# A change to a kernel

A Trainium2 kernel in raw Bass. Each change is traced through the code before it is run; then its result is given, and at the end why.

## The inputs

The reference program's inputs, by name, type and shape:

~~~text
dense_ctx: float32 [512, 16]
ids: int32 [512, 27]
tbl_0: float32 [1000, 128]
tbl_1: float32 [1250, 128]
tbl_2: float32 [1000, 128]
tbl_3: float32 [1250, 128]
tbl_4: float32 [125000, 128]
tbl_5: float32 [1250, 128]
tbl_6: float32 [1250, 128]
tbl_7: float32 [12500, 128]
tbl_8: float32 [12500, 128]
tbl_9: float32 [1000, 128]
tbl_10: float32 [12500, 128]
tbl_11: float32 [1000, 128]
tbl_12: float32 [1250, 128]
tbl_13: float32 [1250, 128]
tbl_14: float32 [1000, 128]
tbl_15: float32 [1250, 128]
tbl_16: float32 [12500, 128]
tbl_17: float32 [1250, 128]
tbl_18: float32 [12500, 128]
tbl_19: float32 [12500, 128]
tbl_20: float32 [1250, 128]
tbl_21: float32 [1000, 128]
tbl_22: float32 [1250, 128]
tbl_23: float32 [1250, 128]
tbl_24: float32 [1000, 128]
tbl_25: float32 [12500, 128]
tbl_26: float32 [1000, 128]
W_top1: float32 [367, 512]
b_top1: float32 [512]
W_top2: float32 [512, 256]
b_top2: float32 [256]
W_top3: float32 [256, 1]
~~~

## The kernel

This version passes the check below.

~~~python
import concourse.bass as bass
from concourse import mybir
from contextlib import ExitStack
FP32 = mybir.dt.float32
FP32R = mybir.dt.float32r
INT32 = mybir.dt.int32
ALU = mybir.AluOpType
ACT = mybir.ActivationFunctionType
P = 128
B = 512
D = 128
F = 27
FP = 32
NCTX = 16
NPAIR = F * (F - 1) // 2
H1, H2 = 512, 256
J1, J2 = H1 // P, H2 // P
CH = B // P
NS = 4
NQ = P // NS
GB = 2
GF = 4
N_PICK = 8
IDS_PARTS = [(0, 1), (1, 3), (3, N_PICK)]
RING = 15
SPLITS = 3
ROW_CHUNKS = 3
ACT_HOT = 2
KT = 4
REPEATED = range(3, 6)
SLOTS = [
    (9, range(0, 8, 2), range(19, 23)),
    (10, range(7, 11), range(23, 27)),
    (19, range(12, 20, 2), range(0, 4)),
    (16, range(11, 19, 2), range(6, 10))]
ROWS = [F + len(REPEATED)] * 3 + [F]
FR = ROWS[0]
M_GRAM = 32 * (NS - 1) + FR
def position(row):
    return row if row < F else REPEATED[row - F]
def pair_places():
    places = {}
    for g, (split, left, right) in enumerate(SLOTS):
        for t in range(KT):
            for row in range(ROWS[g]):
                m, n = position(row), (left if row < split else right)[t]
                if m != n:
                    places.setdefault((min(m, n), max(m, n)), (32 * g + row, t))
    assert len(places) == NPAIR
    return places
PAIR_AT = pair_places()
CTX_ROWS = 32 - ROWS[3]
CTX_AT = [(row, min(CTX_ROWS, NCTX - row), 96 + ROWS[3], row // CTX_ROWS) for row in range(0, NCTX, CTX_ROWS)]
def plan_features(rows):
    order = sorted(range(F), key=lambda f: (rows[f], f))
    return sorted(order[:N_PICK]) + sorted(order[N_PICK:])
GATHER_POS = range(N_PICK, F)
GROUPS = [range(a, min(a + GF, F)) for a in range(N_PICK, F, GF)]
GRAMS_OF_CHUNK = 4
STEP_Q = NQ // GRAMS_OF_CHUNK
BANK_Q = STEP_Q // GB
BANK_COLS = BANK_Q * NS * F
assert BANK_COLS <= 512
def turns(chunk, first=0, end=len(GROUPS)):
    return [("turn", chunk, k) for k in range(first, end)]
def grams(chunk, first=0, end=GRAMS_OF_CHUNK):
    return [("gram", chunk * GRAMS_OF_CHUNK + i) for i in range(first, end)]
def layer(n, chunk):
    return [(f"layer{n}", chunk)]
def weave(*runs):
    return [step for run in runs for step in run]
def picks(first, end):
    return [("pick", i) for i in range(first, end)]
STEPS = weave(
    picks(0, 4), turns(0, 0, 1), picks(4, 5), turns(0, 1, 2), picks(5, 6), turns(0, 2, 3), picks(6, 7), turns(0, 3, 4),
    picks(7, N_PICK), turns(0, 4),
    grams(0, 0, 2), turns(1, 0, 1), grams(0, 2, 3), turns(1, 1, 3), grams(0, 3, 4), turns(1, 3),
    grams(1, 0, 2), turns(2, 0, 1), grams(1, 2, 3), layer(1, 0), turns(2, 1, 2), grams(1, 3), layer(2, 0), turns(2, 2, 3),
    layer(3, 0), layer(1, 1), turns(2, 3, 4), layer(2, 1), turns(2, 4), layer(3, 1),
    grams(2, 0, 2), turns(3, 0, 1), grams(2, 2, 3), turns(3, 1, 2), grams(2, 3), turns(3, 2, 3),
    layer(1, 2), turns(3, 3, 4), layer(2, 2), layer(3, 2), turns(3, 4),
    grams(3), layer(1, 3), layer(2, 3), layer(3, 3))
FILLS = [s for s in STEPS if s[0] in ("pick", "turn")]
def on_act(step):
    return step[0] == "pick" or step[2] % 2 == 1
def evicted(step):
    return sum(1 for s in FILLS[:FILLS.index(step) + 1] if on_act(s) == on_act(step))
def turned_at(step):
    return sum(1 for s in FILLS[:FILLS.index(step) + 1] if s[0] == "turn")
def build(nc, ids, ids_t, tables, feature, ctx_t, w1, b1, w2, b2, w3, out):
    with ExitStack() as stack:
        def sbuf(name, shape, dt=FP32):
            return stack.enter_context(nc.sbuf_tensor(name, shape, dt))
        def psum(name, shape):
            return stack.enter_context(nc.psum_tensor(name, shape, FP32))
        def sem(name):
            return stack.enter_context(nc.semaphore(name))
        picked = [tables[feature[pos]] for pos in range(N_PICK)]
        blocks = [-(-t.shape[0] // P) for t in picked]
        parts = [t.shape[0] // b for t, b in zip(picked, blocks)]
        assert all(p * b == t.shape[0] for p, b, t in zip(parts, blocks, picked))
        first_block = [sum(blocks[:i]) for i in range(N_PICK + 1)]
        max_blocks = max(blocks)
        spread = P - 16
        idx = sbuf("idx", [P, CH, F], INT32)
        ids_all = sbuf("ids_all", [P, N_PICK, B], INT32)
        row_of = {b: sbuf(f"row_of_{b}", [P, b]) for b in sorted(set(blocks))}
        minus_row = {b: sbuf(f"minus_row_{b}", [P, b]) for b in sorted(set(blocks))}
        table = sbuf("table", [P, 2, max_blocks, D])
        table_hi = sbuf("table_hi", [P, SPLITS, max_blocks, D], FP32R)
        table_lo = sbuf("table_lo", [P, SPLITS, max_blocks, D], FP32R)
        hot = sbuf("hot", [P, RING, B], FP32R)
        distance = sbuf("distance", [P, ACT_HOT, B])
        ident = sbuf("ident", [P, P])
        rows = sbuf("rows", [P, ROW_CHUNKS, len(GATHER_POS), D])
        emb = sbuf("emb", [P, CH, NQ, NS, FP])
        z = sbuf("z", [P, KT, B])
        w1s = sbuf("w1s", [P, KT, H1])
        w2s = sbuf("w2s", [P, J1, H2])
        w3s = sbuf("w3s", [P, J2])
        b1s = sbuf("b1s", [P, J1])
        b2s = sbuf("b2s", [P, J2])
        h1 = sbuf("h1", [P, 2, J1, P])
        h2 = sbuf("h2", [P, 2, J2, P])
        y = sbuf("y", [1, B])
        turn_bank = [psum(f"turn_bank_{i}", [P, GF, P]) for i in range(2)]
        gram = psum("gram", [P, 2 * GB, 512])
        hidden = [psum(f"hidden_{i}", [P, 4, P]) for i in range(2)]
        ids_in = sem("ids_in")
        ids_all_in = [sem(f"ids_all_in_{part}") for part in range(len(IDS_PARTS))]
        table_in = [sem(f"table_in_{i}") for i in range(2)]
        gathered = [[sem(f"gathered_{c}_{k}") for k in range(len(GROUPS))] for c in range(CH)]
        rows_numbered = sem("rows_numbered")
        rows_negated = sem("rows_negated")
        ident_zeroed = sem("ident_zeroed")
        ident_made = sem("ident_made")
        emb_zeroed = sem("emb_zeroed")
        repeated = sem("repeated")
        z_zeroed = sem("z_zeroed")
        z_based = [sem(f"z_based_{e}") for e in ("dve", "act")]
        hi_written = sem("hi_written")
        lo_written = sem("lo_written")
        hot_dve = sem("hot_dve")
        hot_act = sem("hot_act")
        distance_written = sem("distance_written")
        hot_used = sem("hot_used")
        weights_in = sem("weights_in")
        turned = sem("turned")
        emb_act = sem("emb_act")
        emb_dve = sem("emb_dve")
        gram_done = sem("gram_done")
        z_dve = sem("z_dve")
        z_act = sem("z_act")
        l1_done = sem("l1_done")
        h1_written = sem("h1_written")
        l2_done = sem("l2_done")
        h2_written = sem("h2_written")
        l3_done = sem("l3_done")
        y_written = sem("y_written")
        out_stored = sem("out_stored")
        n_weight_dmas = 5 + len(CTX_AT)
        block = stack.enter_context(nc.Block())
        def ids_part(i):
            return next(k for k, (a, e) in enumerate(IDS_PARTS) if a <= i < e)
        def act_blocks(i):
            return range(blocks[i] - ACT_HOT, blocks[i])
        def hot_slot(i, k):
            return (first_block[i] + k) % RING
        def evict_turn(engine, copy, step):
            _, c, k = step
            group = GROUPS[k]
            engine.wait_ge(turned, turned_at(step))
            return copy(emb[:, c, :, :, group[0]:group[-1] + 1],
                        turn_bank[FILLS.index(step) % 2][:, 0:len(group), :].rearrange("p f (s q) -> p q s f", s=NS))
        def evict_gram(engine, copy, based, i, quadrants):
            c, part = divmod(i, GRAMS_OF_CHUNK)
            bank, col = (i % 2) * GB, c * P + part * STEP_Q
            def move(s, g, rows, columns):
                src = gram[32 * s:32 * s + rows, bank:bank + GB, 0:BANK_COLS].rearrange(
                    "p k (q s n) -> p k q s n", q=BANK_Q, s=NS)[:, :, :, s, columns[0]:columns[-1] + 1:columns.step]
                dst = z[32 * g:32 * g + rows, :, col + s * NQ:col + s * NQ + STEP_Q]
                return copy(dst.rearrange("p t (k q) -> p k q t", k=GB), src)
            for s in quadrants:
                for g, (_, _, right) in enumerate(SLOTS):
                    last = move(s, g, ROWS[g], right)
            last.then_inc(based, 1)
            engine.wait_ge(based, i + 1)
            for s in quadrants:
                for g, (split, left, _) in enumerate(SLOTS):
                    last = move(s, g, split, left)
            return last
        @block.sync
        def _(sp):
            def load_table(i):
                if i >= 2:
                    sp.wait_ge(lo_written, i - 1)
                view = picked[i].rearrange("(p b) d -> p b d", b=blocks[i])
                for a, e in ((0, spread), (spread, parts[i])):
                    sp.dma_start(table[a:e, i % 2, 0:blocks[i], :], view[a:e, :, :]).then_inc(table_in[i % 2], 16)
            def load_ids(part):
                a, e = IDS_PARTS[part]
                sp.dma_start(ids_all[:, a:e, :].rearrange("p i b -> p (i b)"),
                             ids_t[0:1, a * B:e * B].to_broadcast([P, (e - a) * B])).then_inc(ids_all_in[part], 16)
            sp.dma_start(idx[:, :, :], ids.rearrange("(c p) f -> p c f", p=P)).then_inc(ids_in, 16)
            load_ids(0)
            load_table(0)
            load_ids(1)
            load_table(1)
            load_ids(2)
            for i in range(2, N_PICK):
                load_table(i)
            sp.dma_start(w1s[:, :, :], w1).then_inc(weights_in, 16)
            sp.dma_start(w2s[:, :, :], w2.rearrange("(t p) n -> p t n", p=P)).then_inc(weights_in, 16)
            sp.dma_start(w3s[:, :], w3).then_inc(weights_in, 16)
            sp.dma_start(b1s[:, :], b1).then_inc(weights_in, 16)
            sp.dma_start(b2s[:, :], b2).then_inc(weights_in, 16)
            sp.wait_ge(z_zeroed, 1)
            for row, k, part, t in CTX_AT:
                sp.dma_start(z[part:part + k, t, :], ctx_t[row:row + k, :]).then_inc(weights_in, 16)
            sp.wait_ge(y_written, CH)
            sp.dma_start(out, y[:, :]).then_inc(out_stored, 16)
            sp.wait_ge(out_stored, 16)
        @block.gpsimd
        def _(pool):
            for b in row_of:
                nc.gpsimd.iota(row_of[b][:, :], pattern=[[1, b]], base=0, channel_multiplier=b,
                               allow_small_or_imprecise_dtypes=True).then_inc(rows_numbered, 1)
            nc.gpsimd.memset(ident[:, :], 0.0).then_inc(ident_zeroed, 1)
            pool.wait_ge(ident_zeroed, 1)
            nc.gpsimd.affine_select(out=ident[:, :], in_=ident[:, :], compare_op=ALU.not_equal, fill=1.0,
                                    base=0, pattern=[[-1, P]], channel_multiplier=1).then_inc(ident_made, 1)
            nc.gpsimd.memset(z[:, :, :], 0.0).then_inc(z_zeroed, 1)
            pool.wait_ge(ids_in, 16)
            for c in range(CH):
                for k, group in enumerate(GROUPS):
                    if c >= ROW_CHUNKS:
                        pool.wait_ge(turned, turned_at(("turn", c - ROW_CHUNKS, k)))
                    for pos in group:
                        f = feature[pos]
                        pool.indirect_dma_start(
                            out=rows[:, c % ROW_CHUNKS, pos - N_PICK, :], out_offset=None, in_=tables[f][:, :],
                            in_offset=bass.IndirectOffsetOnAxis(ap=idx[:, c, f:f + 1], axis=0),
                        ).then_inc(gathered[c][k], 16)
        @block.vector
        def _(dve):
            def make_hot(i):
                dve.wait_ge(ids_all_in[ids_part(i)], 16)
                n = parts[i]
                for k in range(blocks[i]):
                    if k in act_blocks(i):
                        continue
                    if first_block[i] + k >= RING:
                        dve.wait_ge(hot_used, first_block[i] + k - RING + 1)
                    nc.vector.tensor_scalar(hot[0:n, hot_slot(i, k), :], ids_all[0:n, i, :],
                                            row_of[blocks[i]][0:n, k:k + 1], None, ALU.is_equal).then_inc(hot_dve, 1)
            def split_low(i):
                n = parts[i]
                dve.wait_ge(hi_written, i + 1)
                if i >= SPLITS:
                    dve.wait_ge(hot_used, first_block[i - SPLITS + 1])
                nc.vector.tensor_tensor(table_lo[0:n, i % SPLITS, 0:blocks[i], :], table[0:n, i % 2, 0:blocks[i], :],
                                        table_hi[0:n, i % SPLITS, 0:blocks[i], :].bitcast(FP32),
                                        ALU.subtract).then_inc(lo_written, 1)
            def repeat(c):
                if c == 0:
                    dve.wait_ge(emb_act, evicted(("pick", REPEATED[-1])))
                nc.vector.tensor_copy(emb[:, c, :, :, F:FR],
                                      emb[:, c, :, :, REPEATED[0]:REPEATED[-1] + 1]).then_inc(repeated, 1)
            nc.vector.memset(emb[:, :, :, :, FR:FP].rearrange("p c q s f -> p (c q s) f"), 0.0).then_inc(emb_zeroed, 1)
            dve.wait_ge(rows_numbered, len(row_of))
            make_hot(0)
            split_low(0)
            split_low(1)
            for step in STEPS:
                if step[0] == "pick":
                    i = step[1]
                    if i + 1 < N_PICK:
                        make_hot(i + 1)
                    if i + 2 < N_PICK:
                        split_low(i + 2)
                    if i == N_PICK - 1:
                        repeat(0)
                elif step[0] == "turn" and not on_act(step):
                    evict_turn(dve, nc.vector.tensor_copy, step).then_inc(emb_dve, 1)
                elif step[0] == "gram":
                    if step[1] == 0:
                        dve.wait_ge(z_zeroed, 1)
                    dve.wait_ge(gram_done, step[1] + 1)
                    evict_gram(dve, nc.vector.tensor_copy, z_based[0], step[1], (0, 1)).then_inc(z_dve, 1)
                    c, part = divmod(step[1], GRAMS_OF_CHUNK)
                    if part == 0 and c + 1 < CH:
                        repeat(c + 1)
        @block.scalar
        def _(act):
            def split_high(i):
                n = parts[i]
                act.wait_ge(table_in[i % 2], 32 * (i // 2 + 1))
                if i >= SPLITS:
                    act.wait_ge(hot_used, first_block[i - SPLITS + 1])
                nc.scalar.copy(table_hi[0:n, i % SPLITS, 0:blocks[i], :], table[0:n, i % 2, 0:blocks[i], :]).then_inc(
                    hi_written, 1)
            def make_hot(i):
                n = parts[i]
                act.wait_ge(ids_all_in[ids_part(i)], 16)
                for d, k in enumerate(act_blocks(i)):
                    if i >= 1:
                        act.wait_ge(hot_act, ACT_HOT * (i - 1) + d + 1)
                    nc.scalar.activation(distance[0:n, d, :], ids_all[0:n, i, :], ACT.Abs,
                                         bias=minus_row[blocks[i]][0:n, k:k + 1]).then_inc(distance_written, 1)
                for d, k in enumerate(act_blocks(i)):
                    if first_block[i] + k >= RING:
                        act.wait_ge(hot_used, first_block[i] + k - RING + 1)
                    act.wait_ge(distance_written, ACT_HOT * i + d + 1)
                    nc.scalar.activation(hot[0:n, hot_slot(i, k), :], distance[0:n, d, :], ACT.Relu,
                                         bias=1.0, scale=-1.0).then_inc(hot_act, 1)
            act.wait_ge(rows_numbered, len(row_of))
            for b in row_of:
                nc.scalar.mul(minus_row[b][:, :], row_of[b][:, :], -1.0).then_inc(rows_negated, 1)
            split_high(0)
            act.wait_ge(rows_negated, len(row_of))
            make_hot(0)
            split_high(1)
            for step in STEPS:
                if step[0] == "pick":
                    i = step[1]
                    fill = FILLS.index(step)
                    if i + 1 < N_PICK:
                        make_hot(i + 1)
                    act.wait_ge(hot_used, first_block[i + 1])
                    nc.scalar.copy(
                        emb[:, :, :, :, i],
                        turn_bank[fill % 2][:, :, :].rearrange("p c (s q) -> p c q s", s=NS)).then_inc(emb_act, 1)
                    if i + 2 < N_PICK:
                        split_high(i + 2)
                elif step[0] == "turn" and on_act(step):
                    evict_turn(act, nc.scalar.copy, step).then_inc(emb_act, 1)
                elif step[0] == "gram":
                    if step[1] == 0:
                        act.wait_ge(z_zeroed, 1)
                    act.wait_ge(gram_done, step[1] + 1)
                    evict_gram(act, nc.scalar.copy, z_based[1], step[1], (2, 3)).then_inc(z_act, 1)
                elif step[0] == "layer1":
                    c = step[1]
                    if c == 0:
                        act.wait_ge(weights_in, 16 * n_weight_dmas)
                    for j in range(J1):
                        if j % 2 == 0:
                            act.wait_ge(l1_done, 2 * c + j // 2 + 1)
                        last = nc.scalar.activation(h1[:, c % 2, j, :], hidden[j // 2][:, j % 2, :], ACT.Relu,
                                                    bias=b1s[:, j:j + 1])
                    last.then_inc(h1_written, 1)
                elif step[0] == "layer2":
                    c = step[1]
                    for j in range(J2):
                        act.wait_ge(l2_done, 2 * c + j + 1)
                        last = nc.scalar.activation(h2[:, c % 2, j, :], hidden[j][:, 2, :], ACT.Relu,
                                                    bias=b2s[:, j:j + 1])
                    last.then_inc(h2_written, 1)
                elif step[0] == "layer3":
                    c = step[1]
                    act.wait_ge(l3_done, c + 1)
                    nc.scalar.copy(y[:, c * P:(c + 1) * P], hidden[0][0:1, 3, :]).then_inc(y_written, 1)
        @block.tensor
        def _(pe):
            def wait_bank(fill):
                if fill >= 2:
                    before = FILLS[fill - 2]
                    pe.wait_ge(emb_act if on_act(before) else emb_dve, evicted(before))
            pe.wait_ge(ident_made, 1)
            for step in STEPS:
                if step[0] == "pick":
                    i = step[1]
                    fill = FILLS.index(step)
                    wait_bank(fill)
                    pe.wait_ge(hi_written, i + 1)
                    n = parts[i]
                    bank = turn_bank[fill % 2][:, :, :].rearrange("p c s -> p (c s)")
                    dve_blocks = blocks[i] - ACT_HOT
                    for k in range(blocks[i]):
                        if k in act_blocks(i):
                            pe.wait_ge(hot_act, ACT_HOT * i + k - dve_blocks + 1)
                        else:
                            pe.wait_ge(hot_dve, first_block[i] - ACT_HOT * i + k + 1)
                        nc.tensor.matmul(bank, table_hi[0:n, i % SPLITS, k, :], hot[0:n, hot_slot(i, k), :],
                                         start=(k == 0), stop=False)
                    pe.wait_ge(lo_written, i + 1)
                    for k in range(blocks[i]):
                        last = nc.tensor.matmul(bank, table_lo[0:n, i % SPLITS, k, :], hot[0:n, hot_slot(i, k), :],
                                                start=False, stop=(k == blocks[i] - 1))
                        last.then_inc(hot_used, 1)
                elif step[0] == "turn":
                    _, c, k = step
                    group = GROUPS[k]
                    fill = FILLS.index(step)
                    wait_bank(fill)
                    pe.wait_ge(gathered[c][k], 16 * len(group))
                    for pos in group:
                        last = nc.tensor.transpose(turn_bank[fill % 2][:, pos - group[0], :],
                                                   rows[:, c % ROW_CHUNKS, pos - N_PICK, :], ident[:, :])
                    last.then_inc(turned, 1)
                elif step[0] == "gram":
                    i = step[1]
                    c, part = divmod(i, GRAMS_OF_CHUNK)
                    if i == 0:
                        pe.wait_ge(emb_zeroed, 1)
                    if i >= 2:
                        pe.wait_ge(z_dve, i - 1)
                        pe.wait_ge(z_act, i - 1)
                    if part == 0:
                        pe.wait_ge(repeated, c + 1)
                        own = [s for s in FILLS if s[0] == "pick" or s[1] == c]
                        pe.wait_ge(emb_act, max(evicted(s) for s in own if on_act(s)))
                        pe.wait_ge(emb_dve, max(evicted(s) for s in own if not on_act(s)))
                    for k in range(GB):
                        for qq in range(BANK_Q):
                            q = part * STEP_Q + k * BANK_Q + qq
                            last = nc.tensor.matmul(
                                gram[0:M_GRAM, (i % 2) * GB + k, qq * NS * F:(qq + 1) * NS * F],
                                emb[:, c, q, :, :].rearrange("p s f -> p (s f)")[:, 0:M_GRAM],
                                emb[:, c, q, :, 0:F], start=True, stop=True)
                    last.then_inc(gram_done, 1)
                elif step[0] == "layer1":
                    c = step[1]
                    cols = slice(c * P, (c + 1) * P)
                    if c == 0:
                        pe.wait_ge(weights_in, 16 * n_weight_dmas)
                    else:
                        pe.wait_ge(y_written, c)
                    pe.wait_ge(z_dve, GRAMS_OF_CHUNK * (c + 1))
                    pe.wait_ge(z_act, GRAMS_OF_CHUNK * (c + 1))
                    for j in range(J1):
                        for t in range(KT):
                            last = nc.tensor.matmul(hidden[j // 2][:, j % 2, :], w1s[:, t, j * P:(j + 1) * P],
                                                    z[:, t, cols], start=(t == 0), stop=(t == KT - 1))
                        if j % 2 == 1:
                            last.then_inc(l1_done, 1)
                elif step[0] == "layer2":
                    c = step[1]
                    pe.wait_ge(h1_written, c + 1)
                    for j in range(J2):
                        for t in range(J1):
                            last = nc.tensor.matmul(hidden[j][:, 2, :], w2s[:, t, j * P:(j + 1) * P],
                                                    h1[:, c % 2, t, :], start=(t == 0), stop=(t == J1 - 1))
                        last.then_inc(l2_done, 1)
                elif step[0] == "layer3":
                    c = step[1]
                    pe.wait_ge(h2_written, c + 1)
                    for t in range(J2):
                        last = nc.tensor.matmul(hidden[0][0:1, 3, :], w3s[:, t:t + 1],
                                                h2[:, c % 2, t, :], start=(t == 0), stop=(t == J2 - 1))
                    last.then_inc(l3_done, 1)
def kernel(**inputs):
    import numpy as _np
    import concourse.bacc as _bacc
    from concourse import mybir as _mybir
    from concourse.bass_utils import run_bass_kernel_spmd as _run
    nc = _bacc.Bacc("TRN2", target_bir_lowering=False, num_devices=1)
    arrays = {}
    def dram(name, a):
        a = _np.ascontiguousarray(a)
        arrays[f"in_{name}_dram"] = a
        return nc.dram_tensor(f"in_{name}_dram", a.shape, _mybir.dt.from_np(a.dtype), kind="ExternalInput").ap()
    ids = dram("ids", inputs["ids"])
    tables = [dram(f"tbl_{f}", inputs[f"tbl_{f}"]) for f in range(F)]
    feature = plan_features([t.shape[0] for t in tables])
    ids_t = dram("ids_t", _np.asarray(inputs["ids"]).T[[feature[pos] for pos in range(N_PICK)]].reshape(1, N_PICK * B))
    ctx_t = dram("ctx_t", _np.asarray(inputs["dense_ctx"]).T)
    w_top1 = _np.asarray(inputs["W_top1"])
    w1_rows = _np.zeros((P, KT, H1), w_top1.dtype)
    first_pair = [f * (F - 1) - f * (f - 1) // 2 - f - 1 for f in range(F)]
    for (m, n), (part, t) in PAIR_AT.items():
        a, b = sorted((feature[m], feature[n]))
        w1_rows[part, t] = w_top1[first_pair[a] + b]
    for row, k, part, t in CTX_AT:
        w1_rows[part:part + k, t] = w_top1[NPAIR + row:NPAIR + row + k]
    w1 = dram("W_top1", w1_rows)
    b1 = dram("b_top1", _np.asarray(inputs["b_top1"]).reshape(J1, P).T)
    w2 = dram("W_top2", inputs["W_top2"])
    b2 = dram("b_top2", _np.asarray(inputs["b_top2"]).reshape(J2, P).T)
    w3 = dram("W_top3", _np.asarray(inputs["W_top3"]).reshape(J2, P).T)
    out = nc.dram_tensor("out_0_dram", (1, B), FP32, kind="ExternalOutput").ap()
    build(nc, ids, ids_t, tables, feature, ctx_t, w1, b1, w2, b2, w3, out)
    r = _run(nc, [arrays], core_ids=[0])
    return _np.asarray(r.results[0]["out_0_dram"]).reshape(B, 1)
~~~

## The check

Each version is built for the chip and then run in the instruction-level simulator with its race detector on. The run must end, and the outputs must be finite and agree with the reference within bounds. A version can fail by a data race, a semaphore race, a deadlock, NaN or inf, wrong values, a read of memory that it has not written, or a refusal by the build. The simulator fills memory that was never written with NaN and refuses most reads of bytes that still belong to an earlier tile.

## Change 1, to the kernel above

~~~diff
--- before.py
+++ after.py
@@ -21,10 +21,12 @@
 GB = 2
 GF = 4
 N_PICK = 8
-IDS_PARTS = [(0, 1), (1, 3), (3, N_PICK)]
+IDS_PARTS = [(0, 1), (1, 2), (2, 3), (3, 5), (5, N_PICK)]
+TABLES = 3
 RING = 15
 SPLITS = 3
 ROW_CHUNKS = 3
+LEAD = 2
 ACT_HOT = 2
 KT = 4
 REPEATED = range(3, 6)
@@ -81,8 +83,11 @@
     layer(1, 2), turns(3, 3, 4), layer(2, 2), layer(3, 2), turns(3, 4),
     grams(3), layer(1, 3), layer(2, 3), layer(3, 3))
 FILLS = [s for s in STEPS if s[0] in ("pick", "turn")]
+EARLY = sum(1 for s in STEPS[:STEPS.index(("gram", 0))] if s in FILLS)
+def bank_number(fill):
+    return fill % 4 if fill < EARLY else fill % 2
 def on_act(step):
-    return step[0] == "pick" or step[2] % 2 == 1
+    return step[0] == "pick" or step[2] % 2 == (1 if step[1] == 0 else 0)
 def evicted(step):
     return sum(1 for s in FILLS[:FILLS.index(step) + 1] if on_act(s) == on_act(step))
 def turned_at(step):
@@ -106,7 +111,7 @@
         ids_all = sbuf("ids_all", [P, N_PICK, B], INT32)
         row_of = {b: sbuf(f"row_of_{b}", [P, b]) for b in sorted(set(blocks))}
         minus_row = {b: sbuf(f"minus_row_{b}", [P, b]) for b in sorted(set(blocks))}
-        table = sbuf("table", [P, 2, max_blocks, D])
+        table = sbuf("table", [P, TABLES, max_blocks, D])
         table_hi = sbuf("table_hi", [P, SPLITS, max_blocks, D], FP32R)
         table_lo = sbuf("table_lo", [P, SPLITS, max_blocks, D], FP32R)
         hot = sbuf("hot", [P, RING, B], FP32R)
@@ -126,9 +131,11 @@
         turn_bank = [psum(f"turn_bank_{i}", [P, GF, P]) for i in range(2)]
         gram = psum("gram", [P, 2 * GB, 512])
         hidden = [psum(f"hidden_{i}", [P, 4, P]) for i in range(2)]
+        def bank_of(fill):
+            return (turn_bank + hidden)[bank_number(fill)]
         ids_in = sem("ids_in")
         ids_all_in = [sem(f"ids_all_in_{part}") for part in range(len(IDS_PARTS))]
-        table_in = [sem(f"table_in_{i}") for i in range(2)]
+        table_in = [sem(f"table_in_{i}") for i in range(TABLES)]
         gathered = [[sem(f"gathered_{c}_{k}") for k in range(len(GROUPS))] for c in range(CH)]
         rows_numbered = sem("rows_numbered")
         rows_negated = sem("rows_negated")
@@ -171,8 +178,8 @@
             group = GROUPS[k]
             engine.wait_ge(turned, turned_at(step))
             return copy(emb[:, c, :, :, group[0]:group[-1] + 1],
-                        turn_bank[FILLS.index(step) % 2][:, 0:len(group), :].rearrange("p f (s q) -> p q s f", s=NS))
-        def evict_gram(engine, copy, based, i, quadrants):
+                        bank_of(FILLS.index(step))[:, 0:len(group), :].rearrange("p f (s q) -> p q s f", s=NS))
+        def evict_gram(engine, copy, based, i, samples):
             c, part = divmod(i, GRAMS_OF_CHUNK)
             bank, col = (i % 2) * GB, c * P + part * STEP_Q
             def move(s, g, rows, columns):
@@ -180,34 +187,31 @@
                     "p k (q s n) -> p k q s n", q=BANK_Q, s=NS)[:, :, :, s, columns[0]:columns[-1] + 1:columns.step]
                 dst = z[32 * g:32 * g + rows, :, col + s * NQ:col + s * NQ + STEP_Q]
                 return copy(dst.rearrange("p t (k q) -> p k q t", k=GB), src)
-            for s in quadrants:
+            for s in samples:
                 for g, (_, _, right) in enumerate(SLOTS):
                     last = move(s, g, ROWS[g], right)
-            last.then_inc(based, 1)
-            engine.wait_ge(based, i + 1)
-            for s in quadrants:
+                last.then_inc(based, 1)
+            for n, s in enumerate(samples):
+                engine.wait_ge(based, len(samples) * i + n + 1)
                 for g, (split, left, _) in enumerate(SLOTS):
                     last = move(s, g, split, left)
             return last
         @block.sync
         def _(sp):
             def load_table(i):
-                if i >= 2:
-                    sp.wait_ge(lo_written, i - 1)
+                if i >= TABLES:
+                    sp.wait_ge(lo_written, i - TABLES + 1)
                 view = picked[i].rearrange("(p b) d -> p b d", b=blocks[i])
                 for a, e in ((0, spread), (spread, parts[i])):
-                    sp.dma_start(table[a:e, i % 2, 0:blocks[i], :], view[a:e, :, :]).then_inc(table_in[i % 2], 16)
+                    sp.dma_start(table[a:e, i % TABLES, 0:blocks[i], :], view[a:e, :, :]).then_inc(table_in[i % TABLES], 16)
             def load_ids(part):
                 a, e = IDS_PARTS[part]
                 sp.dma_start(ids_all[:, a:e, :].rearrange("p i b -> p (i b)"),
                              ids_t[0:1, a * B:e * B].to_broadcast([P, (e - a) * B])).then_inc(ids_all_in[part], 16)
             sp.dma_start(idx[:, :, :], ids.rearrange("(c p) f -> p c f", p=P)).then_inc(ids_in, 16)
-            load_ids(0)
-            load_table(0)
-            load_ids(1)
-            load_table(1)
-            load_ids(2)
-            for i in range(2, N_PICK):
+            for i in range(N_PICK):
+                if i < len(IDS_PARTS):
+                    load_ids(i)
                 load_table(i)
             sp.dma_start(w1s[:, :, :], w1).then_inc(weights_in, 16)
             sp.dma_start(w2s[:, :, :], w2.rearrange("(t p) n -> p t n", p=P)).then_inc(weights_in, 16)
@@ -229,7 +233,6 @@
             pool.wait_ge(ident_zeroed, 1)
             nc.gpsimd.affine_select(out=ident[:, :], in_=ident[:, :], compare_op=ALU.not_equal, fill=1.0,
                                     base=0, pattern=[[-1, P]], channel_multiplier=1).then_inc(ident_made, 1)
-            nc.gpsimd.memset(z[:, :, :], 0.0).then_inc(z_zeroed, 1)
             pool.wait_ge(ids_in, 16)
             for c in range(CH):
                 for k, group in enumerate(GROUPS):
@@ -258,7 +261,7 @@
                 dve.wait_ge(hi_written, i + 1)
                 if i >= SPLITS:
                     dve.wait_ge(hot_used, first_block[i - SPLITS + 1])
-                nc.vector.tensor_tensor(table_lo[0:n, i % SPLITS, 0:blocks[i], :], table[0:n, i % 2, 0:blocks[i], :],
+                nc.vector.tensor_tensor(table_lo[0:n, i % SPLITS, 0:blocks[i], :], table[0:n, i % TABLES, 0:blocks[i], :],
                                         table_hi[0:n, i % SPLITS, 0:blocks[i], :].bitcast(FP32),
                                         ALU.subtract).then_inc(lo_written, 1)
             def repeat(c):
@@ -267,17 +270,17 @@
                 nc.vector.tensor_copy(emb[:, c, :, :, F:FR],
                                       emb[:, c, :, :, REPEATED[0]:REPEATED[-1] + 1]).then_inc(repeated, 1)
             nc.vector.memset(emb[:, :, :, :, FR:FP].rearrange("p c q s f -> p (c q s) f"), 0.0).then_inc(emb_zeroed, 1)
+            nc.vector.memset(z[:, :, :], 0.0).then_inc(z_zeroed, 1)
             dve.wait_ge(rows_numbered, len(row_of))
-            make_hot(0)
-            split_low(0)
-            split_low(1)
+            for i in range(LEAD):
+                make_hot(i)
+                split_low(i)
             for step in STEPS:
                 if step[0] == "pick":
                     i = step[1]
-                    if i + 1 < N_PICK:
-                        make_hot(i + 1)
-                    if i + 2 < N_PICK:
-                        split_low(i + 2)
+                    if i + LEAD < N_PICK:
+                        make_hot(i + LEAD)
+                        split_low(i + LEAD)
                     if i == N_PICK - 1:
                         repeat(0)
                 elif step[0] == "turn" and not on_act(step):
@@ -294,12 +297,12 @@
         def _(act):
             def split_high(i):
                 n = parts[i]
-                act.wait_ge(table_in[i % 2], 32 * (i // 2 + 1))
+                act.wait_ge(table_in[i % TABLES], 32 * (i // TABLES + 1))
                 if i >= SPLITS:
                     act.wait_ge(hot_used, first_block[i - SPLITS + 1])
-                nc.scalar.copy(table_hi[0:n, i % SPLITS, 0:blocks[i], :], table[0:n, i % 2, 0:blocks[i], :]).then_inc(
+                nc.scalar.copy(table_hi[0:n, i % SPLITS, 0:blocks[i], :], table[0:n, i % TABLES, 0:blocks[i], :]).then_inc(
                     hi_written, 1)
-            def make_hot(i):
+            def measure(i):
                 n = parts[i]
                 act.wait_ge(ids_all_in[ids_part(i)], 16)
                 for d, k in enumerate(act_blocks(i)):
@@ -307,6 +310,8 @@
                         act.wait_ge(hot_act, ACT_HOT * (i - 1) + d + 1)
                     nc.scalar.activation(distance[0:n, d, :], ids_all[0:n, i, :], ACT.Abs,
                                          bias=minus_row[blocks[i]][0:n, k:k + 1]).then_inc(distance_written, 1)
+            def make_hot(i):
+                n = parts[i]
                 for d, k in enumerate(act_blocks(i)):
                     if first_block[i] + k >= RING:
                         act.wait_ge(hot_used, first_block[i] + k - RING + 1)
@@ -316,22 +321,28 @@
             act.wait_ge(rows_numbered, len(row_of))
             for b in row_of:
                 nc.scalar.mul(minus_row[b][:, :], row_of[b][:, :], -1.0).then_inc(rows_negated, 1)
+            act.wait_ge(rows_negated, len(row_of))
+            measure(0)
             split_high(0)
-            act.wait_ge(rows_negated, len(row_of))
             make_hot(0)
-            split_high(1)
+            for i in range(1, LEAD):
+                split_high(i)
+                measure(i)
+                make_hot(i)
+            split_high(LEAD)
             for step in STEPS:
                 if step[0] == "pick":
                     i = step[1]
                     fill = FILLS.index(step)
-                    if i + 1 < N_PICK:
-                        make_hot(i + 1)
                     act.wait_ge(hot_used, first_block[i + 1])
                     nc.scalar.copy(
                         emb[:, :, :, :, i],
-                        turn_bank[fill % 2][:, :, :].rearrange("p c (s q) -> p c q s", s=NS)).then_inc(emb_act, 1)
-                    if i + 2 < N_PICK:
-                        split_high(i + 2)
+                        bank_of(fill)[:, :, :].rearrange("p c (s q) -> p c q s", s=NS)).then_inc(emb_act, 1)
+                    if i + LEAD < N_PICK:
+                        measure(i + LEAD)
+                        make_hot(i + LEAD)
+                    if i + LEAD + 1 < N_PICK:
+                        split_high(i + LEAD + 1)
                 elif step[0] == "turn" and on_act(step):
                     evict_turn(act, nc.scalar.copy, step).then_inc(emb_act, 1)
                 elif step[0] == "gram":
@@ -363,8 +374,9 @@
         @block.tensor
         def _(pe):
             def wait_bank(fill):
-                if fill >= 2:
-                    before = FILLS[fill - 2]
+                others = [f for f in range(fill) if bank_number(f) == bank_number(fill)]
+                if others:
+                    before = FILLS[others[-1]]
                     pe.wait_ge(emb_act if on_act(before) else emb_dve, evicted(before))
             pe.wait_ge(ident_made, 1)
             for step in STEPS:
@@ -374,7 +386,7 @@
                     wait_bank(fill)
                     pe.wait_ge(hi_written, i + 1)
                     n = parts[i]
-                    bank = turn_bank[fill % 2][:, :, :].rearrange("p c s -> p (c s)")
+                    bank = bank_of(fill)[:, :, :].rearrange("p c s -> p (c s)")
                     dve_blocks = blocks[i] - ACT_HOT
                     for k in range(blocks[i]):
                         if k in act_blocks(i):
@@ -395,7 +407,7 @@
                     wait_bank(fill)
                     pe.wait_ge(gathered[c][k], 16 * len(group))
                     for pos in group:
-                        last = nc.tensor.transpose(turn_bank[fill % 2][:, pos - group[0], :],
+                        last = nc.tensor.transpose(bank_of(fill)[:, pos - group[0], :],
                                                    rows[:, c % ROW_CHUNKS, pos - N_PICK, :], ident[:, :])
                     last.then_inc(turned, 1)
                 elif step[0] == "gram":
~~~

### Trace

1. The hunks in order.
- Constants: `IDS_PARTS` has five parts, `TABLES = 3`, `LEAD = 2`.
- Schedule helpers: `EARLY`, `bank_number`, and a new DVE/ACT parity in `on_act`.
- Buffers: `table` goes from 2 to 3 slots, `bank_of` spans `turn_bank + hidden`, and `table_in` has 3 semaphores.
- `evict_turn` uses `bank_of`. `evict_gram` increments and waits per sample.
- SP: `load_table` works modulo 3 and the ids/table loads interleave.
- Pool loses the memset of `z`; DVE gains it.
- DVE: `split_low` reads `i % TABLES`, and `make_hot`/`split_low` run two picks ahead.
- ACT: `measure` is split from `make_hot`, eviction comes first in a pick, and `split_high` runs three ahead.
- PE: `wait_bank` searches for the last fill of the same bank; matmuls and transposes write `bank_of`.

2. Bank numbers. `GROUPS` starts at 8, 12, 16, 20, 24, so there are five turns per chunk. Before `("gram", 0)` stand 8 picks and 5 turns, so `EARLY` = 13. Fills 0..12 take banks 0,1,2,3,0,...,0. Fill 13 takes bank 1 and fill 14 bank 0. `wait_bank(13)` finds fills 1, 5, 9 and waits for 9 (pick 6). `wait_bank(14)` waits for 12 (turn 0,4), and fill 15 waits for 13. Every reuse therefore waits for the last user of the same bank. Each tensor is [P, 4, 128] fp32, 2 KiB, one bank, so the flattened 512-column matmul fits `hidden` too.

3. Can layer 1 write `hidden` while an early fill in it is unread? Early fills 2, 3, 6, 7, 10, 11 use it. Layer 1 waits only on `weights_in`, `z_dve` and `z_act`, but PE has already passed gram 0. There `own` holds all picks and chunk 0 turns, and `pe.wait_ge(emb_act, ...)` and `pe.wait_ge(emb_dve, ...)` take the maximum count. All 13 evictions are complete by then. Layer 1 opens its groups with `start=True`, so old written-bits do no harm.

4. Eviction counts. In chunk 0, turns 1 and 3 go to ACT and 0, 2, 4 to DVE; in later chunks 0, 2, 4 go to ACT and 1, 3 to DVE. `evicted`, the DVE branch and the ACT branch all use the same `on_act`, and each engine walks STEPS in order. `repeat(0)` waits for `evicted(("pick", 5))`: picks 0..5 plus turn (0,1), 7. ACT's seventh increment is pick 5. Counts agree.

5. Table slots. `load_table(3)` waits `lo_written >= 1`, that is `split_low(0)` done. `split_low(0)` itself waited `hi_written >= 1`, so both readers of slot 0 have finished. `load_table(7)` waits 5, meaning table 4, slot 1, correct. `split_high(3)` waits `table_in[0] >= 64` and `split_high(7)` waits `table_in[1] >= 96`: loads 1, 4, 7 at 32 each. The Trainium skill warns that two DMAs in flight sharing a semaphore can fill each other's count; here load i+3 is issued only after load i reached its full count, and the two halves of one load are awaited together.

6. Split slots. `split_high(3)`, inside pick 0, waits `hot_used >= first_block[1]`, which ACT already waited for before the copy. That count comes from low matmuls of table 0, which followed `lo_written`, so neither PE nor DVE still reads slot 0 of `table_hi`. `split_low` has the same wait for `table_lo`.

7. Ids. Part 3 (pictures 3, 4) is issued before `load_table(3)`, part 4 (5..7) after it and before `load_table(4)`. The only wait ahead of part 4 is `lo_written >= 1`, met in the DVE prologue. `ids_part(i)` picks a separate semaphore per part, so no partial count is mixed.

8. Does the prologue deadlock? DVE runs hot(0), low(0), hot(1), low(1). ACT runs measure(0), high(0), hot(0), high(1), measure(1), hot(1), high(2). If the ring wraps in hot(1), the wait is on `hot_used` from pick 0. PE needs for that high(0), low(0) and all hot(0), which both engines issued earlier. It closes.

9. Does the deeper lead deadlock in the loop? At pick i, DVE or ACT fills hot of i+2; block k needs `first_block[i+2] + k - 14` uses. With k at most 14 that is at most all of picks 0..i+1. PE's pick i+1 needs hot, high and low of i+1, all issued at pick i-1 or in the prologue. PE's intervening turns matter too: turn (0,2) is fill 8 and needs fill 4, turn (0,0), which DVE evicts before its pick 4 step. Turn (0,3), fill 10, needs fill 6, evicted by ACT before its pick 5 step. Pick 6, fill 9, needs fill 5; pick 7, fill 11, needs fill 7, which ACT copies before any hot fill in pick 5. With eight blocks each, ACT in pick 0 waits for 9 uses, the first low matmul of pick 1, which PE can reach. No cycle.

10. High and low order: DVE at pick 0 runs `split_low(2)`, needing `hi_written >= 3`, from the prologue `split_high(LEAD)`. At pick 5, `split_low(7)` needs 8, issued by ACT in pick 4. SP's load 7 needs `lo_written` 5, written by DVE in pick 2. All behind.

11. `distance`: `measure(i)` waits `hot_act >= 2(i-1)+d+1`, so the previous Relu has read slot d. `make_hot(i)` waits `distance_written >= 2i+d+1`. `measure(0)` reads `minus_row` after the moved `rows_negated` wait. Ring slots wait `hot_used` as before, with index j-15 released by count j-14.

12. `evict_gram`: two increments per gram. Gram 0: the first left move waits 1, the second sample's waits 2; gram 15 waits 31 and 32. Both increments are issued before the first wait. Samples write different columns `col + s * NQ`, so left of sample 0 overlaps only right of sample 0, whose last move carries the awaited increment; one FIFO engine makes all the increments. Both engines still return a left move for `z_dve`/`z_act`.

13. The moved memset of `z` is an fp32 SBUF write on DVE, legal. DVE and ACT wait `z_zeroed` at gram 0 and SP before the context DMAs. Context rows lie at partitions 123..127; `evict_gram` for slot 3 stops at 122. Pool's gathers never touch `z`.

14. Space. Per partition without the tables: idx 432, ids 16384, hot 30720, distance 4096, ident 512, rows 29184, emb 65536, z 8192, weights 12288 + 32, h1 4096, h2 2048, y 2048: 175568 bytes. The tables take 9·512 = 4608 per block. The Trainium skill's SBUF page gives about 208 KiB usable, 212992. Eight blocks give 212432 plus small row tables (about 64 bytes per distinct block count) and padding, which still fits; nine would not. The eight picked tables have 1000 rows each, so eight blocks each, and the total is at that ceiling of eight blocks.

15. Weighing. No ordering fault is found. The riskiest new access is an early fill in `hidden` ahead of layer 1, closed by the `emb_act` and `emb_dve` waits at gram 0. The remaining doubt is SBUF space, which eight blocks nearly fill. The forecast is a pass.

Verdict before the run: it passes the check (chance of passing: 87 in 100).

### Result

The version passed the check.

## Why change 1 passed

A near version failed with a data race:

~~~text
PsumBankConflict: PSUM bank conflict (core 0): Activation READ(gram) and the earlier DVE READ(gram) both use PSUM bank 2, partitions 32-63, and nothing orders them: the earlier instruction is DVE instruction #69 and engine Activation is only synchronized with DVE instructions through #62.
Prior Instruction I-468 : DVE TensorCopy out=[dt.float32@z_set+131104:[[2048, 30], [1, 8], [512, 4]]] in=[dt.float32@gram_set+65563:[[2048, 30], [512, 2], [108, 4], [1, 4]]]  update:S[z_based_dve]++1
Current Instruction I-869 : ACT TensorCopy wait:S[gram_done]>=1 out=[dt.float32@z_set+196640:[[2048, 27], [1, 8], [512, 4]]] in=[dt.float32@gram_set+65569:[[2048, 27], [512, 2], [108, 4], [1, 4]]] 
~~~

From that version to this one (the hunks that bear on the fault; one other is left out):

~~~diff
--- before.py
+++ after.py
@@ -39,6 +39,4 @@
 FR = ROWS[0]
 M_GRAM = 32 * (NS - 1) + FR
-ALL_MOVES = [(s, g) for s in range(NS) for g in range(len(SLOTS))]
-DVE_MOVES, ACT_MOVES = ALL_MOVES[:7], ALL_MOVES[7:]
 def position(row):
     return row if row < F else REPEATED[row - F]
@@ -182,5 +180,5 @@
             return copy(emb[:, c, :, :, group[0]:group[-1] + 1],
                         bank_of(FILLS.index(step))[:, 0:len(group), :].rearrange("p f (s q) -> p q s f", s=NS))
-        def evict_gram(engine, copy, based, i, places):
+        def evict_gram(engine, copy, based, i, samples):
             c, part = divmod(i, GRAMS_OF_CHUNK)
             bank, col = (i % 2) * GB, c * P + part * STEP_Q
@@ -190,10 +188,12 @@
                 dst = z[32 * g:32 * g + rows, :, col + s * NQ:col + s * NQ + STEP_Q]
                 return copy(dst.rearrange("p t (k q) -> p k q t", k=GB), src)
-            for s, g in places:
-                last = move(s, g, ROWS[g], SLOTS[g][2])
-            last.then_inc(based, 1)
-            engine.wait_ge(based, i + 1)
-            for s, g in places:
-                last = move(s, g, SLOTS[g][0], SLOTS[g][1])
+            for s in samples:
+                for g, (_, _, right) in enumerate(SLOTS):
+                    last = move(s, g, ROWS[g], right)
+                last.then_inc(based, 1)
+            for n, s in enumerate(samples):
+                engine.wait_ge(based, len(samples) * i + n + 1)
+                for g, (split, left, _) in enumerate(SLOTS):
+                    last = move(s, g, split, left)
             return last
         @block.sync
@@ -290,5 +290,5 @@
                         dve.wait_ge(z_zeroed, 1)
                     dve.wait_ge(gram_done, step[1] + 1)
-                    evict_gram(dve, nc.vector.tensor_copy, z_based[0], step[1], DVE_MOVES).then_inc(z_dve, 1)
+                    evict_gram(dve, nc.vector.tensor_copy, z_based[0], step[1], (0, 1)).then_inc(z_dve, 1)
                     c, part = divmod(step[1], GRAMS_OF_CHUNK)
                     if part == 0 and c + 1 < CH:
@@ -350,5 +350,5 @@
                         act.wait_ge(z_zeroed, 1)
                     act.wait_ge(gram_done, step[1] + 1)
-                    evict_gram(act, nc.scalar.copy, z_based[1], step[1], ACT_MOVES).then_inc(z_act, 1)
+                    evict_gram(act, nc.scalar.copy, z_based[1], step[1], (2, 3)).then_inc(z_act, 1)
                 elif step[0] == "layer1":
                     c = step[1]
~~~

`evict_gram` was most easily broken at the PSUM reads. Both engines drain the same gram as soon as `gram_done` arrives, and nothing orders one against the other. What keeps them apart is `src = gram[32 * s:32 * s + rows, ...]` with samples `(0, 1)` on DVE and `(2, 3)` on ACT: DVE reads quadrants 0 and 1, ACT quadrants 2 and 3, of the same banks.

The near version cut a list of 16 (s, g) moves at seven. DVE's last pair was (1, 2) and ACT's first was (1, 3), so both read quadrant 1. The message shows exactly these: I-468 reads from element 65563 (partition 32, column 27) and writes from partition 64, 30 rows, incrementing `z_based_dve`. I-869 reads from 65569 (partition 32, column 33) and writes from partition 96, 27 rows. It names bank 2, partitions 32-63.

The deciding rule is on the skill's PSUM page: two engines may not access one bank and 32-partition quadrant at the same time, reads against reads included. The message enforces it. The new per-sample `based` waits order each engine only with itself. They cover the overlapping z writes, since all right moves of a sample precede its increment.

On a chip. No chip run of this version is shown, and a pass in the simulator leaves that open.

The trace in hindsight. The forecast was right. One detail is false: step 9 has the high split of pick i+1 issued at pick i-1 or in the prologue, while `split_high(i + LEAD + 1)` issues it at pick i-2 or in the prologue; that is earlier, so the conclusion of step 9 stands. Step 12 decided the `z` rewrites: waits 1 and 2 at gram 0, 31 and 32 at gram 15, recounted. It considered only columns of `z`, however, and never the PSUM quadrants that DVE and ACT read together, so the risk shown by the near version was left unclosed. Step 3's waits list is complete for chunk 0, the case at stake; later chunks add `y_written`. Steps 8, 9 and 14 lean on block counts, which follow from the printed row counts: eight for each picked table. The sum of 175568 bytes plus 4608 per block recounts correctly, and the passing build settles that space sufficed.

To carry over. When a change touches how two engines share the draining of a PSUM tile, list for each engine the bank and 32-partition quadrant of every read, since disjoint columns and disjoint destinations do not separate them.
